# Four-layer style-modulated 1D convolution chain with blur and separate edges

A Trainium2 kernel in Tile, and a series of changes to it. Each change is traced through the code, then its result is given.

TensorE forms the modulation scales and variances, and ScalarE with Newton steps on the Vector engine turns the variances into demodulation factors. For each index q, `stage1`, `stage2` and `stage3` compose the layers' weights on TensorE into the taps `Wq`, and five products per q, each in one or more `product` calls, convolve them with combinations of the input planes held in `Ts`. `turn_of` is a software pipeline: one turn finishes q, prepares the weights and inputs of q + 1 and q + 2, and starts the weight chain of q + 4. The sequence edges take a separate path through `Xm`, `Ye`, `Ue` and `Ve`, spread over the turns by `SIDE`, `SLOTS` and `LATE`. The program enters `tc.manual_schedule()`, and the framework orders engines and slot reuse by tracking the reads and writes of every tile.

## The inputs

The reference program's inputs, by name, type and shape:

~~~text
x: float32 [128, 64, 1024]
cond_512: float32 [128, 128]
L0_cond_weights: float32 [4, 64, 64, 3]
L0_cond_biases: float32 [4, 64]
L0_cond_mod_w: float32 [4, 64, 128]
L0_cond_mod_b: float32 [4, 64]
~~~

## The kernel

This version passes the check below. Parts that the changes do not touch are left out, as marked.

~~~python
from contextlib import ExitStack
import concourse.bass as bass
import concourse.tile as tile
from concourse import mybir
from concourse._compat import with_exitstack
F32 = mybir.dt.float32
AF = mybir.ActivationFunctionType
ALU = mybir.AluOpType
PSUM = bass.MemoryType.PSUM
NL = 4
C = 64
K = 3
EPS = 1e-8
SCALE = 1.0 / float((C * K**2) ** 0.5)
BLUR2 = [x / 32.0 for x in (1.0, 6.0, 15.0, 20.0, 15.0, 6.0, 1.0)]
@with_exitstack
def kernel_body(
    ctx: ExitStack,
    tc: tile.TileContext,
    x: bass.AP,
    x_ends: bass.AP,
    params_s: bass.AP,
# ... lines 23 to 25 left out
):
    nc = tc.nc
    NP, P, NXC = x.shape
    B = 2 * NP
    NQ = B // 4
    HB = B // 2
    NT = 9
    T, Bo = slice(0, C), slice(C, P)
    HALF = (T, Bo)
    nc_v, nc_a, nc_g = nc.vector, nc.scalar, nc.gpsimd
    ctx.enter_context(tc.manual_schedule())
    const = ctx.enter_context(tc.tile_pool(name="const", bufs=1))
    setup = ctx.enter_context(tc.tile_pool(name="setup", bufs=2))
    wd_pool = ctx.enter_context(tc.tile_pool(name="wd_pool", bufs=4))
    s_pool = ctx.enter_context(tc.tile_pool(name="s_pool", bufs=4))
    r_pool = ctx.enter_context(tc.tile_pool(name="r_pool", bufs=2))
    wf_pool = ctx.enter_context(tc.tile_pool(name="wf_pool", bufs=3))
    tpool = ctx.enter_context(tc.tile_pool(name="tpool", bufs=2))
    mpool = ctx.enter_context(tc.tile_pool(name="mpool", bufs=1))
    gpool = ctx.enter_context(tc.tile_pool(name="gpool", bufs=1))
    opool = ctx.enter_context(tc.tile_pool(name="opool", bufs=2))
    ps_conv = ctx.enter_context(tc.tile_pool(name="ps_conv", bufs=2, space=PSUM))
    ps_w = ctx.enter_context(tc.tile_pool(name="ps_w", bufs=1, space=PSUM))
    ps_y = ctx.enter_context(tc.tile_pool(name="ps_y", bufs=1, space=PSUM))
    NM = 2 * C
    N1 = 16
    PS = NM + N1 + 2 * NL
    par_s = const.tile([P, PS + NM + B - N1], F32, name="par_s")
    KC = K * C
    par = const.tile([P, 8 * KC + C], F32, name="par")
# ... lines 56 to 66 left out
    def mwT(l):
        at = C * (l - 2) if l >= 2 else PS + C * l
        return par_s[:, at : at + C]
    def styT(bs):
        at = NM if bs.stop <= N1 else PS + NM - N1
        return par_s[:, at + bs.start : at + bs.stop]
    def weights(at):
        return par[:, at : at + KC].rearrange("i (k o) -> i k o", k=K)
    w1r, idn = weights(KC), par[:, 2 * KC : 2 * KC + C]
    wio = {2: weights(0), 3: weights(cuts[1]), 0: weights(cuts[2]), 1: weights(cuts[2] + KC)}
    woi = {2: weights(cuts[1] + KC), 0: weights(cuts[2] + 2 * KC), 1: weights(cuts[2] + 3 * KC)}
    NX = 2
    PL = NXC // 3
    Xs = [const.tile([P, 2, NXC], F32, name=f"X{i}") for i in range(NX)]
    def load(q, planes=slice(0, 3)):
        if q < NQ:
            at = slice(planes.start * PL, planes.stop * PL)
            for c in range(2):
                nc.sync.dma_start(Xs[q % NX][:, c, at], x[2 * q + c, :, at])
    one = const.tile([P, 1], F32, name="one")
    eps = const.tile([P, 1], F32, name="eps")
    Z = const.tile([P, 384], F32, name="Z")
    E = const.tile([P, NT, C], F32, name="E")
    w1s = const.tile([P, K + 1, K, C], F32, name="w1s")
# ... lines 91 to 96 left out
    Xe = const.tile([P, B, 8], F32, name="Xe")
    def unit(pool, name):
        if pool is ps_w:
            return [pool.tile([P, 512], F32, tag=f"u{r}", name=f"{name}_{r}") for r in range(2)]
        t = pool.tile([P, 2, 512], F32, tag="u", name=name)
        return [t[:, r, :] for r in range(2)]
    NB = 340
    Y = ps_y.tile([P, 2, 512], F32, name="Y")
    def zeros_to_y(sets, n, start=True):
        for i in range(sets):
            rows = HALF[i % 2]
            for cols in HALF:
                nc.tensor.matmul(
# ... lines 110 to 112 left out
                    start=start,
                    stop=True,
                    skip_group_check=not start,
                )
    sc, ssq, var, dm, nw = (
        const.tile([P, NL, B], F32, name=n) for n in ("sc", "ssq", "var", "dm", "nw")
    )
    wsq = const.tile([P, NL, K, C], F32, name="wsq")
    q2 = const.tile([P, NL, C], F32, name="q2")
    mbs = const.tile([P, NL], F32, name="mbs")
    def by_layer(ps, bs):
        n = bs.stop - bs.start
        return ps[:, : NL * n].rearrange("c (l b) -> c l b", l=NL)
    def mod_matmul(bs, ps, ls=range(NL)):
        for l in ls:
            for cols in HALF:
                nc.tensor.matmul(
                    by_layer(ps, bs)[cols, l], mwT(l), styT(bs), start=True, stop=True
                )
    def mod_scale(bs, src, ls):
        m = mbs[:, ls, None].to_broadcast([P, ls.stop - ls.start, bs.stop - bs.start])
        nc_v.scalar_tensor_tensor(
            sc[:, ls, bs], by_layer(src, bs)[:, ls], SCALE, m, op0=ALU.mult, op1=ALU.add
        )
    def mod_by_layer(bs, src, dst, f):
        for l in range(NL):
            nc_a.activation(
                dst[:, l, bs], by_layer(src, bs)[:, l], f, bias=mbs[:, l : l + 1], scale=SCALE
            )
    def mod_square(bs, ls=slice(0, NL)):
        nc_v.tensor_mul(ssq[:, ls, bs], sc[:, ls, bs], sc[:, ls, bs])
    def q2_sum(ls):
        nc_v.tensor_add(q2[T, ls], wsq[T, ls, 0, :], wsq[T, ls, 1, :])
        nc_v.tensor_add(q2[T, ls], q2[T, ls], wsq[T, ls, 2, :])
    def var_matmul(bs, ps, ls=range(NL), start=True):
        for l in ls:
            first = start if isinstance(start, bool) else l == start[0]
            for cols in HALF:
                nc.tensor.matmul(
# ... lines 152 to 154 left out
                    start=first,
                    stop=True,
                    skip_group_check=not first,
                )
    def var_root(bs, src, ls=slice(0, NL), dst=None, eng=nc_a):
        src = by_layer(src, bs)[:, ls]
        dst = dm[:, ls, bs] if dst is None else dst
        nc_a.activation(dst, src, AF.Abs_reciprocal_sqrt, bias=eps)
        if eng is nc_a:
            nc_a.activation(var[:, ls, bs], src, AF.Identity, bias=eps)
        else:
            eng.tensor_scalar(var[:, ls, bs], src, EPS, None, op0=ALU.add)
    d2 = const.tile([P, 16], F32, name="d2")
    n2 = const.tile([P, 16], F32, name="n2")
    def newton(v, y, n):
        nc_v.tensor_mul(n, y, v)
        nc_v.scalar_tensor_tensor(n, n, -0.5, y, op0=ALU.mult, op1=ALU.mult)
        nc_v.scalar_tensor_tensor(y, n, 1.5, y, op0=ALU.add, op1=ALU.mult)
    def first_inverse(bs, src):
        var_root(bs, src, slice(2, 3), d2[:, None], nc_v)
        newton(var[:, 2, bs], d2, n2)
    def var_newton(bs, ls=slice(0, NL)):
        newton(var[:, ls, bs], dm[:, ls, bs], nw[:, ls, bs])
    ALT, ODD, DOWN = slice(0, 4, 2), slice(1, 4, 2), (slice(3, 4), slice(1, 2))
    tA, tB, tC, t0, t0b, t0c, t3, td, tb = (
        const.tile([P, NQ, 2], F32, name=n) for n in ("tA", "tB", "tC", "t0", "t0b", "t0c", "t3", "td", "tb")
    )
    def table(eng, t, bs, upper, lower, src, mul):
        qs = slice(bs.start // 4, bs.stop // 4)
        for rows, sel in ((T, upper), (Bo, lower)):
            sel = sel if isinstance(sel, tuple) else (sel,)
            n = 2 // len(sel)
            for i, s in enumerate(sel):
                v = src.rearrange("c (q s) -> c q s", s=4)[rows, :, s]
                dst = t[rows, qs, n * i : n * (i + 1)]
                if isinstance(mul, float):
                    eng.tensor_scalar_mul(dst, v, mul)
                else:
                    m = mul.rearrange("c (q s) -> c q s", s=4)[rows, :, s]
                    eng.tensor_mul(dst, v, m)
    def table_A(bs, d):
        table(nc_v, tA, bs, slice(0, 4, 3), slice(1, 3), sc[:, 3, bs], d)
    def table_B(bs):
        table(nc_g, tB, bs, ALT, DOWN, sc[:, 2, bs], sc[:, 1, bs])
    def table_0(bs):
        table(nc_g, t0, bs, ALT, ODD, sc[:, 0, bs], 1.0)
    def table_0_kinds():
        for t, f in ((t0b, 1.0 / 3.0), (t0c, -2.0)):
            nc_g.tensor_scalar_mul(t, t0, f)
    def table_C(bs, eng=nc_g):
        table(eng, tC, bs, slice(0, 2), slice(2, 4), dm[:, 1, bs], dm[:, 0, bs])
    def table_3(bs):
        table(nc_g, t3, bs, ALT, ODD, dm[:, 3, bs], var[:, 3, bs])
        table(nc_g, td, bs, slice(0, 2), slice(2, 4), dm[:, 3, bs], 1.0)
    def table_b(bs):
        table(nc_g, tb, bs, slice(0, 2), slice(2, 4), oc[:, bs], 1.0)
    def blur_scale(ks):
        for i in ks:
            nc_a.activation(w1s[:, i], w1r, AF.Copy, scale=BLUR2[i])
    def blur_matmul(ps, ks):
# ... lines 215 to 220 left out
                    plan[r].append((b, i, j, lo))
        plan[1].reverse()
        for k in ks:
            for r, rows in enumerate(HALF):
                if k >= len(plan[r]):
                    continue
                b, i, j, lo = plan[r][k]
                for cols in HALF:
                    nc.tensor.matmul(
                        ps[r][cols, C * (i - lo) : C * (j - lo)],
                        idn[rows],
                        w1s[rows, min(b, n - 1 - b), i - b : j - b],
                        start=False,
                        stop=(k == len(plan[r]) - 1),
                        skip_group_check=True,
                    )
    def blur_copy(ps, engs):
        for r, (i, j) in enumerate(((0, 5), (5, NT))):
            dst, src = E[:, i:j].rearrange("c e i -> c (e i)"), ps[r][:, : (j - i) * C]
            if engs[r] is nc_a:
                nc_a.copy(dst, src)
            else:
                engs[r].tensor_copy(dst, src)
    w3 = wio[3]
    Wq = {}
    chain = {}
    def scaled_copy(eng, dst, src, f):
        if eng is nc_a:
            nc_a.activation(dst, src, AF.Copy, scale=f)
        else:
            eng.tensor_scalar(dst, src, f, None, op0=ALU.mult)
    w3x = const.tile([P, 5, C], F32, name="w3x")
    w2n = const.tile([P, 2, C], F32, name="w2n")
    En = const.tile([P, 4, C], F32, name="En")
    def split_weights():
        nc_g.tensor_copy(w3x[:, :K], w3)
        nc_g.tensor_add(w3x[:, K:], w3[:, : K - 1], w3[:, 1:])
        nc_g.tensor_add(w2n, woi[2][:, : K - 1], woi[2][:, 1:])
        nc_g.tensor_scalar_mul(w2n, w2n, -1.0)
    def negated_taps():
        nc_g.tensor_scalar_mul(En, E[:, 1:8:2], -1.0)
    DIRECT = 3
    def scale3(q, engs=(nc_a, nc_a)):
        wd = []
        src = w3 if q < DIRECT else w3x
        n = src.shape[1]
        for j in range(2):
            t = wd_pool.tile([P, 5, C], F32, tag="wd", name=f"wd{q}_{j}")
            scaled_copy(engs[j], t[:, :n], src, tA[:, q, j : j + 1])
            wd.append(t)
        chain[q] = wd
    def tap_matmul(ps, wd, at, n, weight, taps, first=False, last=False):
        for r, rows in enumerate(HALF):
            for c, cols in enumerate(HALF):
                nc.tensor.matmul(
                    ps[r][cols, at * C : (at + n) * C],
                    weight[rows],
                    wd[c if r == 0 else 1 - c][rows, taps],
                    start=first,
                    stop=last,
                    skip_group_check=True,
                )
    def s_tiles(q):
        t = s_pool.tile([P, 2, 8, C], F32, tag="S", name=f"S{q}")
        return [t[:, r] for r in range(2)], t
    def flat(t):
        return t.rearrange("c a o -> c (a o)")
    EVEN = slice(0, K, 2)
    plain = set()
    def stage1(q, pool=None, engs=(nc_a, nc_a), between=None):
        wd = chain[q]
        ps = unit(pool or ps_w, f"psS{q}")
        plain.add(q)
        for k in range(K):
            tap_matmul(ps, wd, k, K, woi[2][:, k, :], slice(0, K), first=k == 0, last=k == K - 1)
        if between:
            between()
        st, _ = s_tiles(q)
        for r in range(2):
            scaled_copy(engs[r], flat(st[r][:, 2:7]), ps[r][:, : 5 * C], tB[:, q, r : r + 1])
        chain[q] = st
        return ps
    def stage1_a(q, ps=None):
        ps = ps or unit(ps_w, f"psS{q}")
        wd = chain[q]
        tap_matmul(ps, wd, 3, 2, woi[2][:, 0, :], EVEN, first=True)
        tap_matmul(ps, wd, 4, 2, woi[2][:, 2, :], EVEN)
        tap_matmul(ps, wd, 2, 1, woi[2][:, 1, :], slice(1, 2))
        st, t = s_tiles(q)
        for r in range(2):
            src = ps[r][:, 2 * C : 6 * C].rearrange("c (a o) -> c a o", o=C)
            scaled_copy(nc_a, st[r][:, 0:7:2], src, tB[:, q, r : r + 1])
        chain[q] = wd, ps, st, t
    def stage1_b(q, eng=nc_v):
        wd, ps, st, t = chain[q]
        tap_matmul(ps, wd, 3, 1, w2n[:, 0, :], slice(3, 4))
        tap_matmul(ps, wd, 5, 1, w2n[:, 1, :], slice(4, 5), last=True)
        for r in range(2):
            at = slice(3, 6, 1 if eng is nc_v else 2)
            sums = blocks(ps, at)[r]
            n = sums.shape[1]
            p1 = st[r][:, 0:1, :].to_broadcast([P, n, C])
            nc_v.scalar_tensor_tensor(
                st[r][:, at, :], sums, tB[:, q, r : r + 1], p1, op0=ALU.mult, op1=ALU.add
            )
        if eng is not nc_v:
            eng.tensor_add(t[:, :, 4], t[:, :, 4], t[:, :, 0])
        chain[q] = st
        whole[q] = t
    SHARED = 5, 6
    pshare = const.tile([P, 2, 2, C], F32, name="pshare")
    whole, shared_ps = {}, {}
    later = wsq.rearrange("c l k o -> c (l k) o")
    Ed, Wd = later[:, :6], later[:, 6:8]
    def tap_differences():
        d = Ed[:, :4].rearrange("c (a b) o -> c a b o", a=2)
        for b in range(2):
            nc_g.tensor_sub(d[:, :, b], E[:, 4 * b : 4 * b + 5 : 4], E[:, 2:7:4])
        nc_g.tensor_sub(Ed[:, 4:], En[:, 1:4:2], En[:, 2:3].to_broadcast([P, 2, C]))
    def share_sums(q):
        t = whole[q]
        nc_v.tensor_add(t[:, :, 1:8:6], t[:, :, 2:4], t[:, :, 4:6])
    def chain_matmul(dst, weight, st, slots, last=False):
        for r, rows in enumerate(HALF):
            for c, cols in enumerate(HALF):
                nc.tensor.matmul(
                    dst[r][cols],
                    weight[rows],
                    st[c if r == 0 else 1 - c][rows, slots, :],
                    start=False,
                    stop=last,
                    skip_group_check=True,
                )
    def share(q, ps):
        p12, p34 = (blocks(ps, slice(i, i + 1)) for i in SHARED)
        chain_matmul(p12, E[:, 2], chain[q], slice(1, 2))
        chain_matmul(p34, E[:, 6], chain[q], slice(1, 2))
        chain_matmul(p34, En[:, 2], chain[q], slice(7, 8))
    def share_out(q, ps):
        for r, src in enumerate(blocks(ps, slice(SHARED[0], SHARED[1] + 1))):
            nc_a.copy(pshare[:, r], src)
    def share_copy(q):
        ps = unit(ps_w, f"psR{q}")
        for r in range(2):
            nc_a.copy(
                ps[r][:, 2 * C : 6 * C].rearrange("c (a b o) -> c a b o", a=2, b=2),
                pshare[:, r, :, None, :].to_broadcast([P, 2, 2, C]),
            )
        shared_ps[q] = ps
# ... lines 370 to 392 left out
    def stage2(q, pool=None, engs=(nc_a, nc_a), between=None):
        st = chain[q]
        shared = q in shared_ps
        ps = stage2_rest(q) if shared else unit(pool or ps_w, f"psR{q}")
        for n, e in enumerate(() if shared else (-2, -1, 0, 1, 2, 3, 4, 5, 6)):
            if e % 2 == 0:
# ... lines 399 to 402 left out
            for r, rows in enumerate(HALF):
                for c, cols in enumerate(HALF):
                    src = st[c if r == 0 else 1 - c]
                    nc.tensor.matmul(
# ... lines 407 to 410 left out
                        stop=(n == 8),
                        skip_group_check=True,
                    )
        if between:
            between()
        t = r_pool.tile([P, 2, 10, C], F32, tag="R", name=f"R{q}")
# ... lines 417 to 420 left out
    TAPS = slice(0, 9, 3), slice(1, 9, 3), slice(2, 9, 3)
    def tap(kind, g):
        return K * g + kind
    def new_w(q):
        Wq[q] = (
            wf_pool.tile([P, 9, 2, C], F32, tag="Wf", name=f"Wf{q}"),
            wf_pool.tile([P, 3, K, 2, C], F32, tag="H", name=f"H{q}"),
        )
    def tap_shares():
        nc_g.tensor_sub(Wd[:, 0], woi[0][:, 0, :], woi[0][:, 1, :])
        nc_g.tensor_sub(Wd[:, 1], woi[0][:, 2, :], woi[0][:, 1, :])
    def blocks(ps, at):
        return [b.rearrange("c (a o) -> c a o", o=C)[:, at, :] for b in ps]
    def same_row(dst, weight, t, slots, first=False, last=False):
        for r, rows in enumerate(HALF):
            for c, cols in enumerate(HALF):
                nc.tensor.matmul(
# ... lines 438 to 441 left out
                    stop=last,
                    skip_group_check=True,
                )
    def w_by_group(q, r):
        return Wq[q][0][:, :, r].rearrange("c (g k) o -> c g k o", k=K)
    def stage3_out(q, ps, kinds, engs=(nc_a, nc_a)):
        for r in range(2):
# ... lines 449 to 451 left out
            scaled_copy(engs[r], dst, src, t0[:, q, r : r + 1])
    def r_sums(q, eng):
        t = chain[q]
        for r in (slice(0, 2),) if eng is nc_v else PAIR:
            eng.tensor_add(t[:, r, 7:10], t[:, r, 0:6:2], t[:, r, 1:7:2])
    shared_w = {}
    def stage3_b(q, ps, ahead):
        new_w(q)
        t = chain[q]
        plan = (
            (slice(3, 4), w0s[1][:, 2, :], slice(5, 6)),
            (slice(3, 4), w0s[1][:, 1, :], slice(6, 7)),
            (slice(4, 5), w0s[2][:, 2, :], slice(6, 7)),
            (slice(0, 3), woi[0][:, 1, :], slice(7, 10)),
        )
        for i, (at, weight, slots) in enumerate(plan):
            if ahead and i == len(plan) - 1:
                share(ahead, ps)
            same_row(blocks(ps, at), weight, t, slots, i == 0, i == len(plan) - 1)
        pw = shared_w[q] = unit(ps_w, f"psW{q}")
        same_row(blocks(pw, slice(0, 1)), woi[0][:, 0, :], t, slice(0, 1))
        for r in range(2):
            src = ps[r][:, : K * C].rearrange("c (a o) -> c a o", o=C)
# ... lines 475 to 480 left out
    def stage3_a(q):
        t, pw = chain[q], shared_w.pop(q)
        plan = (
            (slice(1, 6, 2), Wd[:, 0], slice(1, 6, 2)),
            (slice(2, 7, 2), Wd[:, 1], slice(0, 5, 2)),
            (slice(2, 7, 2), woi[0][:, 0, :], slice(2, 7, 2)),
            (slice(3, 6, 2), woi[0][:, 2, :], slice(1, 4, 2)),
        )
        for i, (at, weight, slots) in enumerate(plan):
# ... lines 490 to 494 left out
    def stage3(q, part, pool=None, engs=(nc_a, nc_a)):
        t = chain[q]
        ps = unit(pool or ps_w, f"psW{q}_{part}")
        if part == 0:
            new_w(q)
        kinds = ((0, 1), (2,))[part]
        n = 0
        for i, kind in enumerate(kinds):
            for k in range(K):
                gs = [g for g in range(K) if 0 <= K * g + kind - k < 7]
                lo, m = gs[0], len(gs)
                first = K * lo + kind - k
                n += 1
                step = len(kinds)
                at = slice(i + step * lo, i + step * (lo + m - 1) + 1, step)
                same_row(
                    blocks(ps, at),
                    w0s[kind][:, k, :],
                    t,
                    slice(first, first + K * (m - 1) + 1, K),
                    n == 1,
                    n == K * len(kinds),
                )
        stage3_out(q, ps, kinds, engs)
        return ps
    def identity(q):
        for r in range(2):
            nc_a.activation(x3[:, r], idn3, AF.Copy, scale=t3[:, q, r : r + 1])
    def residual(q, made):
        W = Wq[q][0]
# ... lines 525 to 531 left out
    def sum_of(out, x, f, y, op=ALU.add):
        nc_v.scalar_tensor_tensor(out, x, f, y, op0=ALU.mult, op1=op)
    def taps(q):
        W, H_ = Wq[q]
        merged = (*(W[:, i] for i in TAPS), *(H_[:, i] for i in range(3)))
        return [t.rearrange("c g r o -> c g (r o)") for t in merged]
# ... lines 538 to 543 left out
    def combine_b(q, steps=range(3)):
        a, b, c, h1, h2, h3 = taps(q)
        plan = (h2, c, -0.5, a), (h1, b, -3.0, h2, ALU.subtract), (h2, h2, -1.0 / 3.0, b)
        for i in steps:
            sum_of(*plan[i])
    NJ = NB + 2
    Ts = {}
    Gs = {}
    A = {}
    SLOT = {0: ("T04", 0), 4: ("T04", 1), 1: ("T12", 0), 2: ("T12", 1), 3: ("T3", 0)}
    BOTH_PAIRS = slice(0, 2)
    PAIR = slice(0, 1), slice(1, 2)
    def plane(buf, i, pairs=BOTH_PAIRS):
        at = PL * (2 - i) if i < 3 else PL * 2 + 1
        return buf[:, pairs, at : at + NJ]
    def t_tile(q, tag):
        if (q, tag) not in Ts:
            Ts[q, tag] = tpool.tile([P, 2, 1 + (tag != "T3"), PL], F32, tag=tag, name=f"{tag}_{q}")
        return Ts[q, tag]
    def g_tile(q):
        if q not in Gs:
            Gs[q] = gpool.tile([P, 2, 3 * PL], F32, tag="G", name=f"G{q}")
        return Xs[q % NX], Gs[q]
    def in3(q, pairs=BOTH_PAIRS):
        if q < NQ:
            X, t = Xs[q % NX], t_tile(q, "T3")
            nc_v.tensor_sub(t[:, pairs, 0, :NJ], plane(X, 3, pairs), plane(X, 1, pairs))
    def in_g01(q, pairs=BOTH_PAIRS):
        if q < NQ:
            X, g = g_tile(q)
            sum_of(g[:, pairs, PL:], X[:, pairs, : 2 * PL], 0.5, X[:, pairs, PL:], ALU.subtract)
    def in_g2(q, pairs=BOTH_PAIRS):
        if q < NQ:
            X, g = g_tile(q)
            sum_of(plane(g, 2, pairs), plane(X, 3, pairs), 0.5, plane(X, 2, pairs), ALU.subtract)
    def in1(q, eng):
        if q < NQ:
            t, g = t_tile(q, "T12"), Gs[q]
            eng.tensor_add(t[:, :, 0, :NJ], plane(g, 2), plane(g, 1))
    def in2(q, eng):
        if q < NQ:
            t, g = t_tile(q, "T12"), Gs[q]
            eng.tensor_sub(t[:, :, 1, :NJ], plane(g, 2), plane(g, 1))
    def in04(q, pairs=BOTH_PAIRS):
        if q < NQ:
            t, g = t_tile(q, "T04"), Gs[q]
            a, b = g[:, pairs, :NJ], g[:, pairs, 2 * PL : 2 * PL + NJ]
            both = lambda v, step: bass.AP(
                v.tensor, v.offset, [*(list(d) for d in v.ap[:-1]), [step, 2], [1, NJ]]
            )
            nc_v.tensor_sub(t[:, pairs, :, :NJ], both(a, PL), both(b, 1))
    def product(q, m, ps, groups=range(K)):
        W, H_ = Wq[q]
        tag, i = SLOT[m]
        for g in groups:
            for s, rows in enumerate(HALF):
                for c, cols in enumerate(HALF):
# ... lines 601 to 604 left out
                    nc.tensor.matmul(
                        ps[s][cols, :NB],
                        w,
                        Ts[q, tag][rows, c, i, g : g + NB],
                        start=(g == 0 and m == 3),
                        stop=(g == K - 1),
                        skip_group_check=True,
                    )
    def m_tile(tag, q, bufs=1):
        return mpool.tile([P, 2, NB], F32, tag=tag, name=f"{tag}_{q}", bufs=bufs)
    m3c, y1w = {}, {}
    def parts(q):
        if isinstance(A[q], list):
            return [(slice(s, s + 1), A[q][s][:, None, :NB]) for s in range(2)]
        return [(slice(0, 2), A[q][:, :, :NB])]
    def banks(q):
        return A[q] if isinstance(A[q], list) else [A[q][:, s] for s in range(2)]
    Y_banks = [Y[:, s] for s in range(2)]
    def open_a(q):
        A[q] = ps_conv.tile([P, 2, 512], F32, tag="u", name=f"psA{q}")
        return banks(q)
    def conv3(q, pool=None):
        if pool:
            A[q] = unit(pool, f"psA{q}")
        elif q not in A:
            open_a(q)
        product(q, 3, banks(q))
    def copy_m3(q):
        m3c[q] = m_tile("m3", q)
        for s, a in parts(q):
            nc_a.copy(m3c[q][:, s], a)
    def conv1(q, *groups):
        product(q, 1, banks(q), groups or range(K))
    def sum1(q):
        y1w[q] = m_tile("y1", q, 2)
        for s, a in parts(q):
            sum_of(y1w[q][:, s], a, 2.0, m3c[q][:, s])
    def conv2(q, *groups):
        product(q, 2, banks(q), groups or range(K))
    def sum2(q, steps=(0, 1), wide=True):
        if 0 in steps:
            m3 = m3c.pop(q)
# ... lines 647 to 651 left out
    def conv4(q, *groups):
        product(q, 4, Y_banks, groups or range(K))
    def conv0(q, *groups):
        product(q, 0, banks(q), groups)
    os = {}
    def output(q, i, s, eng=nc_a):
        if q not in os:
            os[q] = opool.tile([P, 2, K, NB], F32, tag="o", name=f"o{q}")
        d3, add = td[:, q, s : s + 1], tb[:, q, s : s + 1]
        src = (banks(q)[s][:, :NB], y1w[q][:, s], Y[:, s, :NB])[i]
        dst = os[q][:, s, i]
        if eng is nc_a:
            nc_a.activation(dst, src, AF.Identity, bias=add, scale=d3)
        else:
            eng.tensor_scalar(dst, src, d3, add, op0=ALU.mult, op1=ALU.add)
    def store(q, s, planes=slice(0, K), queue=nc.sync):
        queue.dma_start(
            out[q, :, s, planes.start * NB : planes.stop * NB],
            os[q][:, s, planes].rearrange("c i j -> c (i j)"),
        )
    raw = const.tile([P, 512], F32, name="raw")
    WIDE = 6
    ends_ps = {}
    def slot(matmuls, n, ps, wide=WIDE):
        matmuls(ps)
        ends_ps[0] = ps, max(n, wide)
    def last(i, n, j):
        ps, w = ends_ps[0]
        return ps[i][:, : n * w].rearrange("c (b j) -> c b j", b=n)[:, :, :j]
    a1, b1s, c0f, c2f, Da, oc = (
        const.tile([P, B], F32, name=n) for n in ("a1", "b1s", "c0f", "c2f", "Da", "oc")
    )
    wsum = const.tile([P, 3, C], F32, name="wsum")
    cc = [const.tile([P, B], F32, name=f"cc{l}") for l in range(2)]
    def weight_sums(*layers):
        for i in layers:
            w = (woi[1], wio[2], wio[3])[i]
            nc_g.tensor_add(wsum[:, i, :], w[:, 0, :], w[:, 1, :])
            nc_g.tensor_add(wsum[:, i, :], wsum[:, i, :], w[:, 2, :])
    w0s = [woi[0]] + [const.tile([P, K, C], F32, name=f"w0s{i}") for i in range(2)]
    idn3 = const.tile([P, C], F32, name="idn3")
    x3 = const.tile([P, 2, C], F32, name="x3")
    def scaled_weights():
        for t, f in zip(w0s[1:], (1.0 / 3.0, -2.0)):
            nc_g.tensor_scalar_mul(t, woi[0], f)
        nc_g.tensor_scalar_mul(idn3, idn, 1.0 / 3.0)
    def vector_a1(bs):
        nc_g.tensor_mul(a1[:, bs], sc[:, 2, bs], sc[:, 1, bs])
    def vector_Da(bs):
        nc_g.tensor_mul(Da[:, bs], sc[:, 3, bs], dm[:, 2, bs])
    def with_bias(dst, v, l, bs):
        n = bs.stop - bs.start
        nc_g.tensor_mul(dst[:, bs], v[:, bs], bb[:, l : l + 1].to_broadcast([P, n]))
    def vector_c0(bs):
        with_bias(c0f, dm[:, 1], 0, bs)
    def vector_b1(bs):
        with_bias(b1s, sc[:, 2], 1, bs)
    def vector_c2(bs):
        with_bias(c2f, sc[:, 3], 2, bs)
    def const_matmul(l, bs, ps):
        src = c0f if l == 0 else cc[l - 1]
        for cols in HALF:
            nc.tensor.matmul(
                ps[cols, : bs.stop - bs.start], wsum[T, l, :], src[T, bs], start=True, stop=True
            )
    def const_of(l, bs):
        n = bs.stop - bs.start
        at = NB + 4 + l * n
        return Y[:, 0, at : at + n]
    def var_of(bs):
        return Y[:, 0, NB + 4 + 3 * (bs.stop - bs.start) :]
    def const_first(l, bs):
        src = c0f if l == 0 else cc[l - 1]
        for cols in HALF:
            nc.tensor.matmul(
# ... lines 727 to 729 left out
                start=False,
                stop=True,
                skip_group_check=True,
            )
    def const_rest(l, bs, src):
# ... lines 735 to 744 left out
    Xm = const.tile([P, B, 8], F32, name="Xm")
    Xs0 = [Xm[:, :HB], Xm[:, HB:]]
    a0, c0, a2, c2 = (const.tile([P, HB], F32, name=n) for n in ("a0", "c0", "a2", "c2"))
    g1 = const.tile([P, 6, C], F32, name="g1")
    Ye = [const.tile([P, HB, 8], F32, name=f"Ye{s}") for s in range(2)]
    Ue = [const.tile([P, HB, 11], F32, name=f"Ue{s}") for s in range(2)]
    Ve = [const.tile([P, HB, 12], F32, name=f"Ve{s}") for s in range(2)]
    Oe = const.tile([P, B, 3], F32, name="Oe")
# ... lines 753 to 763 left out
    def spread(t, n):
        return t[:, :, None].to_broadcast([P, t.shape[1], n])
    def blurred(g, src, k1, k3, part):
        for b, f in list(enumerate((k1, k3, k3, k1)))[2 * part : 2 * part + 2]:
            dst = g[:, b : b + K, :]
            nc_v.scalar_tensor_tensor(dst, src, f, dst, op0=ALU.mult, op1=ALU.add)
    def setup_x(h):
        bs = slice(h * HB, (h + 1) * HB)
        nc_v.tensor_tensor(Xm[:, bs], Xe[:, bs], spread(sc[:, 0, bs], 8), op=ALU.mult)
    def setup0():
        for rows, bs in ((T, slice(0, HB)), (Bo, slice(HB, B))):
            nc_v.tensor_mul(a0[rows], dm[rows, 1, bs], dm[rows, 0, bs])
            nc_v.tensor_copy(c0[rows], c0f[rows, bs])
    def setup1(part):
        blurred(g1, woi[1], 0.25, 0.75, part)
    def setup3():
        for rows, bs in ((T, slice(0, HB)), (Bo, slice(HB, B))):
            nc_v.tensor_copy(a2[rows], Da[rows, bs])
            nc_v.tensor_copy(c2[rows], c2f[rows, bs])
    def ends_matmul(ps, n, taps, weight, moving, wide=WIDE):
        for i in reversed(range(taps)):
# ... lines 785 to 787 left out
            for r, rows in enumerate(HALF):
                for c, cols in enumerate(HALF):
                    dst = ps[r][cols, : HB * w].rearrange("c (b j) -> c b j", j=w)
                    nc.tensor.matmul(
# ... lines 792 to 795 left out
                        stop=(i == 0),
                        skip_group_check=True,
                    )
    def ends0(ps):
        ends_matmul(
            ps, 6, K, lambda i, r, c: wio[0][:, i, :], lambda i, r, c, m: Xs0[c][:, :, i : i + m]
        )
    def rest0():
        for s in range(2):
            dst = Ye[s][:, :, 1:7]
            nc_v.tensor_tensor(dst, last(s, HB, 6), spread(a0, 6), op=ALU.mult)
    def add0(s):
        dst = Ye[s][:, :, 1:7]
        nc_v.tensor_tensor(dst, dst, spread(c0, 6), op=ALU.add)
    def ends1(part):
        n = 5 - part
        def weight(i, r, c):
            return g1[:, 2 * i + (part if c == 0 else 1 - part), :]
        def moving(i, r, c, m):
            col = 2 - i + (c + part if c else 0)
            return Ye[c][:, :, col : col + m]
        return lambda ps: ends_matmul(ps, n, K, weight, moving)
# ... lines 818 to 844 left out
    def rest2():
        for s in range(2):
            dst = Ve[s][:, :, 2:10]
            nc_v.tensor_tensor(dst, last(s, HB, 8), spread(a2, 8), op=ALU.mult)
    def add2(s):
        dst = Ve[s][:, :, 2:10]
        nc_v.tensor_tensor(dst, dst, spread(c2, 8), op=ALU.add)
    def blur_side(s, part):
        at = (2 * s, 0, 0)[part]
        src = (Ve[s], Ue[s], Ve[s])[part][:, :, at : at + 10 - part]
        dst = (Ue[s], Ve[s], Ue[s])[part][:, :, : 9 - part]
        nc_v.tensor_tensor(dst, src[:, :, :-1], src[:, :, 1:], op=ALU.add)
# ... lines 857 to 882 left out
    PART = slice(0, 16), slice(16, 32), slice(32, B)
    pm = [unit(ps_conv, f"psM{i}") for i in range(2)]
    BOTH = nc_a, nc_v
    LATER = slice(PART[0].stop, B)
# ... lines 887 to 920 left out
    def rest_of_var():
        var_matmul(first, pm[0][1], (0, 1, 3))
        mod_matmul(LATER, pm[1][1], (0, 1))
    stage1(0, None, BOTH, rest_of_var)
    in_g01(0, PAIR[0])
    scale3(1)
    scale3(2)
    def rest_of_scales():
        var_root(first, pm[0][1], eng=nc_v)
        var_newton(first)
        table_C(first, nc_v)
# ... lines 932 to 937 left out
    stage1(1, ps_conv)
    in_g01(0, PAIR[1])
    in3(0)
    nc_v.memset(Xs[1][:, :, 0:1], 0.0)
    load(1)
    stage3(0, 0, None, BOTH)
    stage3(0, 1, ps_conv, BOTH)
    const_first(0, first)
    stage1(2)
    combine_a(0)
    const_rest(0, first, const_of(0, first))
    in_g2(0)
    load(NX)
    split_weights()
    in1(0, nc_v)
    combine_b(0)
    in2(0, nc_v)
    stage2(1, ps_conv)
    conv3(0)
    copy_m3(0)
    const_first(1, first)
    const_rest(1, first, const_of(1, first))
    in3(1)
    stage3(1, 0)
    mod_by_layer(LATER, raw, sc, AF.Identity)
    conv1(0)
    const_first(2, first)
    sum1(0)
    in04(0)
    const_rest(2, first, const_of(2, first))
    table_b(first)
    for of in (table_B, vector_a1, table_0, vector_b1, vector_c2):
        of(PART[1])
    negated_taps()
    stage3(1, 1)
    mod_by_layer(LATER, raw, ssq, AF.Square)
    scale3(3)
    conv2(0)
    REST = PART[2]
    SLOTS = {
        10: (ends0, 6, rest0),
        14: (ends1(0), 5, lambda: rest1(0)),
        15: (ends1(1), 4, lambda: rest1(1)),
        19: (ends2, 8, rest2),
    }
    def high(n):
        return Y[:, 1, NB + 4 : NB + 4 + n]
    SMALL = {
        1: (0, PART[1]),
        2: (1, PART[1]),
        3: (2, PART[1]),
        4: (0, REST),
        5: (1, REST),
        6: (2, REST),
    }
    def small(q):
        l, bs = SMALL[q]
        dst = high(bs.stop - bs.start)
        src = c0f if l == 0 else cc[l - 1]
        for cols in HALF:
            nc.tensor.matmul(
                dst[cols], wsum[T, l, :], src[T, bs], start=False, stop=True, skip_group_check=True
            )
    def small_rest(q):
        l, bs = SMALL[q]
        const_rest(l, bs, high(bs.stop - bs.start))
    def layers(i, j):
        return REST, slice(i, j)
    EXTRA = {
# ... lines 1007 to 1018 left out
    TABLES = {
# ... lines 1020 to 1023 left out
    SIDE = {
        4: lambda: var_newton(*layers(3, 4)),
        5: lambda: small_rest(4),
        6: lambda: small_rest(5),
        7: lambda: (small_rest(6), table_b(REST)),
        8: lambda: setup_x(0),
        9: lambda: setup_x(1),
        10: setup0,
        11: lambda: add0(0),
        12: lambda: add0(1),
        13: lambda: setup1(0),
        15: setup3,
        16: lambda: rest1_bias(0),
        17: lambda: rest1_bias(1),
        18: lambda: (rest1_edges(0), rest1_edges(1)),
        20: lambda: add2(0),
        21: lambda: add2(1),
        22: lambda: blur_side(0, 0),
        23: lambda: blur_side(1, 0),
        24: lambda: blur_side(0, 1),
        25: lambda: blur_side(1, 1),
        26: lambda: blur_side(0, 2),
        27: lambda: blur_side(1, 2),
    }
    LATE = {13: lambda: setup1(1)}
    def extra(*at):
        EXTRA.get(at, lambda: None)()
    def side(work, q):
        work.get(q, lambda: None)()
    AHEAD = 3
    FIRST = AHEAD + 1
    def sharing(q):
        return FIRST < q < NQ - 4
    def late(q):
        return AHEAD <= q < NQ - 2
    def outputs(q, i):
        for r in range(2):
            output(q, i, r)
            if late(q):
                store(q, r, slice(i, i + 1))
    def early_turn(q):
        n, c, s = q + 1, q + 2, q + 3 + (q >= AHEAD)
        twice = q == AHEAD
        if q == 1:
            nc.sync.dma_start(Xe, x_ends)
        stage2(c)
        sum2(q, wide=False)
        if q == 0:
            in_g01(n)
        if q == 1:
            in_g2(n)
            load(n + NX)
        combine_a(n)
        combine_b(n)
        if q == 0:
            in_g2(n)
            load(n + NX)
        conv4(q)
        if q == 0:
            var_matmul(PART[1], var_of(PART[1]), start=False)
            var_root(PART[1], var_of(PART[1]))
            var_newton(PART[1])
            table_A(PART[1], dm[:, 2, PART[1]])
# ... lines 1087 to 1106 left out
        if q > 1:
            in_g01(c)
        stage3(c, 1)
        conv0(q, 0)
# ... lines 1111 to 1121 left out
        if q > 1:
            in_g2(c)
            if not late(q):
                load(c + NX)
        extra(q, 1)
# ... lines 1127 to 1129 left out
        if q == 1:
            in_g01(c)
        conv0(q, 1)
        if twice:
# ... lines 1134 to 1142 left out
        if q == 0:
            in_g01(c)
        if q == 1:
            in_g2(c)
            load(c + NX)
        if q:
# ... lines 1149 to 1157 left out
    def turn_of(q):
        n, c, s = q + 1, q + 2, q + 4
        entry = q == FIRST
        stage2(c)
        if not entry:
            identity(n)
            if s < NQ:
                scale3(s)
        if entry:
            sum2(q, wide=False)
            conv4(q)
            combine_a(n)
            r_sums(c, nc_v)
        else:
            conv2(q)
            r_sums(c, nc_g)
            sum2(q)
            in2(n, nc_g)
        side(TABLES, q)
        for i in range(3):
            load(c + 1, slice(i, i + 1))
        stage3_b(c, open_a(n), c + 1 if sharing(q) else 0)
        if entry:
            conv0(q, 0, 1)
        else:
            combine_a(n, True)
            conv4(q)
        stage3_a(c)
        combine_b(n)
        conv3(n)
        copy_m3(n)
        if entry:
            outputs(q, 2)
        else:
            conv0(q, 0)
        if s < NQ:
            stage1_a(s)
        if not entry:
            outputs(q, 2)
        in04(n)
        in_g2(c)
        if not entry:
            in_g01(c)
        side(SIDE, q)
        if q in SMALL:
            l, bs = SMALL[q]
            nc_v.memset(high(bs.stop - bs.start), 0.0)
        conv0(q, *((2,) if entry else (1, 2)))
        if entry:
            conv1(n, 0, 1)
            outputs(q, 1)
        if s < NQ:
            stage1_b(s)
        if sharing(q + 1):
            share_sums(s)
        if entry:
            in_g01(c)
        if sharing(q):
            share_copy(c + 1)
        if not entry:
            outputs(q, 1)
        outputs(q, 0)
        if q in SLOTS:
            matmuls, width, rest = SLOTS[q]
            conv1(n, 0, 1)
            slot(matmuls, width, Y_banks)
            rest()
        if s == NQ:
            slot(ends3, 3, unit(ps_w, "psE"), 3)
            rest3()
        if q in SMALL:
            small(q)
        conv1(n, *((2,) if entry or q in SLOTS else range(K)))
        sum1(n)
        in3(c)
        side(LATE, q)
        if s == NQ:
            in04(c)
        in1(c, nc_g)
    for q in range(FIRST):
        early_turn(q)
    for q in range(FIRST, NQ - 3):
        turn_of(q)
    q, n, c = NQ - 3, NQ - 2, NQ - 1
    stage2(c)
    conv2(q)
    in2(n, nc_g)
    stage3(c, 0)
    sum2(q, (0,), False)
    combine_a(n)
    sum2(q, (1,))
    conv4(q)
    combine_b(n)
    conv3(n)
    outputs(q, 2)
    copy_m3(n)
    in_g01(c)
    in_g2(c)
    in3(c)
    stage3(c, 1)
    conv0(q, 0)
    conv1(n)
    outputs(q, 1)
    sum1(n)
    combine_a(c)
    combine_b(c, (0,))
    conv0(q, 1, 2)
# ... lines 1265 to 1299 left out
    conv4(q)
    for i, (eng, queue) in enumerate(zip(BOTH, (nc.sync, nc_a))):
        output(q, 2, i, eng)
        store(q, i, slice(2, K), queue)
    conv0(q, *range(K))
    for i, (eng, queue) in enumerate(zip(BOTH, (nc_a, nc.sync))):
        output(q, 0, i, eng)
        store(q, i, slice(0, 1), queue)
def kernel(x, cond_512, L0_cond_weights, L0_cond_biases, L0_cond_mod_w, L0_cond_mod_b):
# ... lines 1309 to 1315 left out
    B, _, L = x.shape
# ... lines 1317 to 1320 left out
    NBL = 170
    PL = 2 * NBL + 4
# ... lines 1323 to 1364 left out
    for name, a in ins.items():
        a = np.ascontiguousarray(a)
        arrays[f"in_{name}"] = a
        args.append(
            nc.dram_tensor(f"in_{name}", a.shape, mybir.dt.from_np(a.dtype), kind="ExternalInput").ap()
        )
    for i, shape in enumerate(([B // 4, 2 * C, 2, 6 * NBL], [2 * C, B * 3])):
        args.append(nc.dram_tensor(f"out_{i}", shape, F32, kind="ExternalOutput").ap())
# ... lines 1373 to 1381 left out
~~~

## The check

Each version is built for the chip and then run in the instruction-level simulator with its race detector on. The run must end, and the outputs must be finite and agree with the reference within bounds. A version can fail by a data race (a PSUM bank conflict among them), a semaphore race, a deadlock, NaN or inf, wrong values, a read of memory that it has not written, or a refusal by the build. The simulator fills memory that was never written with NaN and refuses most reads of bytes that still belong to an earlier tile. Tile gives a tile its slot at its first write; tiles of one tag take their slots in the order in which the code first writes them, while other ready work may be reordered; a deadlock over slots is found when the kernel is built.

## Change 1, to the kernel above

~~~diff
--- before.py
+++ after.py
@@ -249,14 +249,18 @@
             nc_a.activation(dst, src, AF.Copy, scale=f)
         else:
             eng.tensor_scalar(dst, src, f, None, op0=ALU.mult)
-    w3x = const.tile([P, 5, C], F32, name="w3x")
+    w3x = const.tile([P, 6, C], F32, name="w3x")
     w2n = const.tile([P, 2, C], F32, name="w2n")
     En = const.tile([P, 4, C], F32, name="En")
     def split_weights():
         nc_g.tensor_copy(w3x[:, :K], w3)
-        nc_g.tensor_add(w3x[:, K:], w3[:, : K - 1], w3[:, 1:])
+        nc_g.tensor_add(w3x[:, K : K + 2], w3[:, : K - 1], w3[:, 1:])
         nc_g.tensor_add(w2n, woi[2][:, : K - 1], woi[2][:, 1:])
         nc_g.tensor_scalar_mul(w2n, w2n, -1.0)
+    w2o = const.tile([P, C], F32, name="w2o")
+    def outer_taps():
+        nc_g.tensor_add(w3x[:, K + 2], w3[:, 0], w3[:, 2])
+        nc_g.tensor_add(w2o, woi[2][:, 0], woi[2][:, 2])
     def negated_taps():
         nc_g.tensor_scalar_mul(En, E[:, 1:8:2], -1.0)
     DIRECT = 3
@@ -265,7 +269,7 @@
         src = w3 if q < DIRECT else w3x
         n = src.shape[1]
         for j in range(2):
-            t = wd_pool.tile([P, 5, C], F32, tag="wd", name=f"wd{q}_{j}")
+            t = wd_pool.tile([P, 6, C], F32, tag="wd", name=f"wd{q}_{j}")
             scaled_copy(engs[j], t[:, :n], src, tA[:, q, j : j + 1])
             wd.append(t)
         chain[q] = wd
@@ -303,9 +307,10 @@
     def stage1_a(q, ps=None):
         ps = ps or unit(ps_w, f"psS{q}")
         wd = chain[q]
-        tap_matmul(ps, wd, 3, 2, woi[2][:, 0, :], EVEN, first=True)
-        tap_matmul(ps, wd, 4, 2, woi[2][:, 2, :], EVEN)
-        tap_matmul(ps, wd, 2, 1, woi[2][:, 1, :], slice(1, 2))
+        for n, k in enumerate((1, 0, 2)):
+            at = (3, 2, 5)[k]
+            tap_matmul(ps, wd, at, 1, woi[2][:, k, :], slice(k, k + 1), first=n == 0)
+        tap_matmul(ps, wd, 4, 1, w2o, slice(5, 6))
         st, t = s_tiles(q)
         for r in range(2):
             src = ps[r][:, 2 * C : 6 * C].rearrange("c (a o) -> c a o", o=C)
@@ -324,7 +329,11 @@
                 st[r][:, at, :], sums, tB[:, q, r : r + 1], p1, op0=ALU.mult, op1=ALU.add
             )
         if eng is not nc_v:
-            eng.tensor_add(t[:, :, 4], t[:, :, 4], t[:, :, 0])
+            eng.tensor_sub(t[:, :, 1:8:6], t[:, :, 0:5:4], t[:, :, 2:7:4])
+            eng.tensor_add(t[:, :, 4], t[:, :, 1], t[:, :, 7])
+        else:
+            nc_g.tensor_add(t[:, :, 1], t[:, :, 2], t[:, :, 6])
+            nc_g.tensor_sub(t[:, :, 4], t[:, :, 4], t[:, :, 1])
         chain[q] = st
         whole[q] = t
     SHARED = 5, 6
@@ -968,6 +977,7 @@
     table_b(first)
     for of in (table_B, vector_a1, table_0, vector_b1, vector_c2):
         of(PART[1])
+    outer_taps()
     negated_taps()
     stage3(1, 1)
     mod_by_layer(LATER, raw, ssq, AF.Square)
@@ -1052,6 +1062,7 @@
         work.get(q, lambda: None)()
     AHEAD = 3
     FIRST = AHEAD + 1
+    SPREAD = 8
     def sharing(q):
         return FIRST < q < NQ - 4
     def late(q):
@@ -1198,7 +1209,8 @@
         in_g2(c)
         if not entry:
             in_g01(c)
-        side(SIDE, q)
+        if q < SPREAD or q in SLOTS:
+            side(SIDE, q)
         if q in SMALL:
             l, bs = SMALL[q]
             nc_v.memset(high(bs.stop - bs.start), 0.0)
@@ -1230,6 +1242,8 @@
         conv1(n, *((2,) if entry or q in SLOTS else range(K)))
         sum1(n)
         in3(c)
+        if q >= SPREAD and q not in SLOTS:
+            side(SIDE, q)
         side(LATE, q)
         if s == NQ:
             in04(c)
~~~

The change forms the middle product of `stage1_a` from summed outer taps in `w2o` and a sixth row of `w3x`, corrects slot 4 in `stage1_b`, and moves some `SIDE` work later. Two things are to be checked: whether slot 4 of `S` ends with the same sum before `share_sums` reuses slots 1 and 7, and whether `outer_taps` writes its row before `scale3` reads it.

Write W0 to W2 for the taps of `woi[2]` and x0 to x2 for rows 0 to 2 of `wd`. `stage1_a` opens block 2 with W1x1 under `first=n == 0`. The PSUM page of the Trainium skill says such a start clears the bits of the whole bank in the written quadrants, so blocks 3, 5 and 4 overwrite with W0x0, W2x2 and (W0+W2)(x0+x2). Slots 0, 2, 4 and 6 take blocks 2, 3, 4 and 5.

With `eng` as `nc_v`, slot 4 becomes block 4 plus slot 0. Slot 1 takes slots 2 + 6, and subtracting it leaves W0x2 + W1x1 + W2x0. The other branch adds (slot 0 - slot 2) and (slot 4 - slot 6), the same sum. `share_sums(s)` comes after `stage1_b(s)` and then overwrites slots 1 and 7.

`split_weights()` fills rows 0 to 4 of `w3x` and `outer_taps()` fills row 5. Both precede `scale3(3)`, the first call with q not below `DIRECT`, so all six copied rows are written. The two `SIDE` conditions are complementary, so each entry runs once. In the turns that defer an entry, no line between its two places touches the edge tiles, so its readers still see its result.

Verdict: it passes the check.

Result: the version passed the check.

## Change 2, to the kernel above

~~~diff
--- before.py
+++ after.py
@@ -1052,6 +1052,7 @@
         work.get(q, lambda: None)()
     AHEAD = 3
     FIRST = AHEAD + 1
+    SPREAD = 8
     def sharing(q):
         return FIRST < q < NQ - 4
     def late(q):
@@ -1195,23 +1196,25 @@
         if not entry:
             outputs(q, 2)
         in04(n)
-        in_g2(c)
-        if not entry:
-            in_g01(c)
-        side(SIDE, q)
+        if entry:
+            in_g2(c)
+        if q < SPREAD or q in SLOTS:
+            side(SIDE, q)
         if q in SMALL:
             l, bs = SMALL[q]
             nc_v.memset(high(bs.stop - bs.start), 0.0)
+        if not entry:
+            in_g01(c)
         conv0(q, *((2,) if entry else (1, 2)))
         if entry:
             conv1(n, 0, 1)
             outputs(q, 1)
         if s < NQ:
             stage1_b(s)
-        if sharing(q + 1):
-            share_sums(s)
         if entry:
             in_g01(c)
+        else:
+            in_g2(c)
         if sharing(q):
             share_copy(c + 1)
         if not entry:
@@ -1230,6 +1233,10 @@
         conv1(n, *((2,) if entry or q in SLOTS else range(K)))
         sum1(n)
         in3(c)
+        if sharing(q + 1):
+            share_sums(s)
+        if q >= SPREAD and q not in SLOTS:
+            side(SIDE, q)
         side(LATE, q)
         if s == NQ:
             in04(c)
~~~

The change moves `in_g01`, `in_g2` and `share_sums` later in `turn_of`, and runs some `SIDE` entries after `in3`. Two things are to be checked: whether both parts of `Gs[c]` are first written after the last read of `Gs[n]` and before `in1(c)`, and whether slots 1 and 7 of `S` are filled before `share` reads them.

`gpool` has `bufs=1`, so `Gs[c]` takes the slot of `Gs[n]`. In a turn other than the entry, `in1(n, nc_g)` was issued in the turn before, and `in2(n, nc_g)` and `in04(n)` come earlier in this one. The first write of `Gs[c]` is `in_g01(c)` after the `high` memset, or `in_g2(c)` at entry; both stand behind `in04(n)`. `in_g01` fills columns from `PL` on and `in_g2` the first `NJ`. Both calls precede `in1(c, nc_g)`, and also `in04(c)` when `s == NQ`. `Xs[c % NX]` is reloaded only in the next turn.

`share_sums(s)` reads slots 2 to 5, which `stage1_a(s)` and `stage1_b(s)` fill earlier in the turn, and writes slots 1 and 7. `share` reads tile s = q + 4 from `stage3_b` in turn q + 1, where `c + 1` is q + 4. The guard `sharing(q + 1)` here equals `sharing(q)` there, so every shared tile has its sums first.

The two `SIDE` conditions are complementary, so each entry still runs once. In the turns that defer an entry, no line between its two places touches the edge tiles, so its readers still see its result.

Verdict: it passes the check.

Result: the version passed the check.

## Change 3, on top of change 2

~~~diff
--- before.py
+++ after.py
@@ -1196,25 +1196,24 @@
         if not entry:
             outputs(q, 2)
         in04(n)
-        if entry:
-            in_g2(c)
+        in_g2(c)
+        if not entry:
+            in_g01(c)
         if q < SPREAD or q in SLOTS:
             side(SIDE, q)
         if q in SMALL:
             l, bs = SMALL[q]
             nc_v.memset(high(bs.stop - bs.start), 0.0)
-        if not entry:
-            in_g01(c)
         conv0(q, *((2,) if entry else (1, 2)))
         if entry:
             conv1(n, 0, 1)
             outputs(q, 1)
         if s < NQ:
             stage1_b(s)
+        if sharing(q + 1):
+            share_sums(s)
         if entry:
             in_g01(c)
-        else:
-            in_g2(c)
         if sharing(q):
             share_copy(c + 1)
         if not entry:
@@ -1233,8 +1232,6 @@
         conv1(n, *((2,) if entry or q in SLOTS else range(K)))
         sum1(n)
         in3(c)
-        if sharing(q + 1):
-            share_sums(s)
         if q >= SPREAD and q not in SLOTS:
             side(SIDE, q)
         side(LATE, q)
~~~

The change puts `in_g2`, `in_g01` and `share_sums` back in their earlier places in `turn_of` and keeps the later run of some `SIDE` entries. Two things are to be checked: whether each deferred `SIDE` entry still precedes the `SLOTS` or `LATE` work that reads its result, and whether `Gs[c]` is first written only after `in04(n)` has read `Gs[n]`.

From turn 8 on, `SIDE` entries outside turns 10, 14, 15 and 19 run after `in3(c)`. `setup_x` in turns 8 and 9 fills `Xm`, which `ends0` reads in turn 10. `add0` in turns 11 and 12 completes `Ye`, and `setup1(0)` in turn 13 adds to `g1`; `ends1` reads both in turns 14 and 15. In turn 13 `side(LATE, q)` stands directly behind the deferred call, so `setup1(1)` still adds second. `rest1_bias` and `rest1_edges` in turns 16 to 18 precede slot 19. `add2` and `blur_side` in turns 20 to 27 follow `rest2` in their old order. `setup0` and `setup3`, in turns 10 and 15, keep the early place. Every deferred entry precedes its `SLOTS` or `LATE` reader, and the last `blur_side` precedes `ends3`, which runs in the turn with `s == NQ`, turn 28 for a batch of 128.

`gpool` has one slot for tag "G". `in04(n)` reads `Gs[n]`, and the next line, `in_g2(c)`, is the first write of `Gs[c]` in entry and other turns alike. `in_g01(c)` follows it, so all readers of `Gs[n]` stand before the slot changes owner.

Verdict: it passes the check.

Result: the version passed the check.

## Change 4, to the kernel above

~~~diff
--- before.py
+++ after.py
@@ -1052,6 +1052,7 @@
         work.get(q, lambda: None)()
     AHEAD = 3
     FIRST = AHEAD + 1
+    SPREAD = 8
     def sharing(q):
         return FIRST < q < NQ - 4
     def late(q):
@@ -1230,6 +1231,8 @@
         conv1(n, *((2,) if entry or q in SLOTS else range(K)))
         sum1(n)
         in3(c)
+        if q >= SPREAD and q not in SLOTS:
+            side(SIDE, q)
         side(LATE, q)
         if s == NQ:
             in04(c)
~~~

The change defines `SPREAD` and adds a call of `side(SIDE, q)` after `in3(c)` for turns from `SPREAD` on that are not in `SLOTS`. Two things are to be checked: whether the `SIDE` entries of each turn leave `Ye`, `Ve`, `Ue` and `Xm` with the contributions due exactly once, and whether the added call writes nothing that a pending reader still needs.

The earlier `side(SIDE, q)` behind `in_g01(c)` has no condition. From turn 8 on, every turn outside 10, 14, 15 and 19 therefore makes the call twice. `setup_x` recomputes `Xm` from `Xe` and `sc`, and `blur_side` writes a buffer other than its source, so repeating those gives the same bytes.

`add0(s)` is different: `dst` is both input and output. `rest0` leaves the product with `a0` in `Ye` in turn 10; turn 11 then adds `c0` to `Ye[0]` twice, and turn 12 does so for `Ye[1]`. In turn 13 `setup1(0)` accumulates 0.25 and 0.75 of `woi[1]` into `g1` twice, making 0.5 and 1.5, while `setup1(1)` adds its 0.75 and 0.25 once. Turns 20 and 21 add `c2` to `Ve` twice.

The second place opens no race: the added writes are tracked against readers, and `ends1(0)` comes a turn later. It reads `Ye` carrying two biases and `g1` with unequal halves. The edge path then carries these sums through `Ue` and `Ve`, so the output's edge columns are wrong.

Verdict: it gives wrong values.

Result: the version gave wrong values.

~~~text
output 0 (128, 64, 1024): relative error 2.676e-02 (under 2e-2 is asked for); farthest at (104, 0, 2): 6.203648090362549 for 3.380521059036255
~~~

## Change 5, to the kernel above

~~~diff
--- before.py
+++ after.py
@@ -324,7 +324,11 @@
                 st[r][:, at, :], sums, tB[:, q, r : r + 1], p1, op0=ALU.mult, op1=ALU.add
             )
         if eng is not nc_v:
-            eng.tensor_add(t[:, :, 4], t[:, :, 4], t[:, :, 0])
+            eng.tensor_sub(t[:, :, 1:8:6], t[:, :, 0:5:4], t[:, :, 2:7:4])
+            eng.tensor_add(t[:, :, 4], t[:, :, 1], t[:, :, 7])
+        else:
+            nc_g.tensor_add(t[:, :, 1], t[:, :, 2], t[:, :, 6])
+            nc_g.tensor_sub(t[:, :, 4], t[:, :, 4], t[:, :, 1])
         chain[q] = st
         whole[q] = t
     SHARED = 5, 6
~~~

The change replaces the end of `stage1_b` with arithmetic that subtracts slots 2 and 6 of `S` from slot 4, using slots 1 and 7 for intermediate values. Two things are to be checked: whether block 4 of `ps` as `stage1_a` builds it contains the products subtracted, and whether slots 1 and 7 hold what `share` needs when it reads them.

Write W0 to W2 for the taps of `woi[2]` and x0 to x2 for rows 0 to 2 of `wd`. The first call in `stage1_a` puts W0x0 in block 3 and W0x2 in block 4, from `EVEN` rows 0 and 2. The second adds W2x0 to block 4 and puts W2x2 in block 5; the third puts W1x1 in block 2. Block 4 is W0x2 + W2x0 and contains neither W0x0 nor W2x2. The copy places blocks 2, 3, 4 and 5, times `tB`, in slots 0, 2, 4 and 6.

In `turn_of`, `stage1_b(s)` runs with `nc_v`. Slot 4 becomes block 4 plus slot 0, that is W0x2 + W1x1 + W2x0, already the whole middle product. The new lines put W0x0 + W2x2 in slot 1 and subtract it from slot 4. The other branch subtracts the same two products.

Slots 1 and 7 as scratch do no harm, since `share_sums(s)` rewrites both before `share` reads them. But it forms slot 1 as slot 2 plus the damaged slot 4, and `share` multiplies `E[:, 2]` and `E[:, 6]` with it. The composed taps are wrong.

Verdict: it gives wrong values.

Result: the version gave wrong values.

~~~text
output 0 (128, 64, 1024): relative error 2.417e-01 (under 2e-2 is asked for); farthest at (101, 57, 623): -2.260568618774414 for 0.7919766306877136
~~~

## Change 6, to the kernel above

~~~diff
--- before.py
+++ after.py
@@ -1052,6 +1052,7 @@
         work.get(q, lambda: None)()
     AHEAD = 3
     FIRST = AHEAD + 1
+    SPREAD = 8
     def sharing(q):
         return FIRST < q < NQ - 4
     def late(q):
@@ -1202,6 +1203,8 @@
         if q in SMALL:
             l, bs = SMALL[q]
             nc_v.memset(high(bs.stop - bs.start), 0.0)
+        if not entry:
+            in_g01(c)
         conv0(q, *((2,) if entry else (1, 2)))
         if entry:
             conv1(n, 0, 1)
~~~

The change defines `SPREAD` and adds a second call of `in_g01(c)` before `conv0` in turns other than the entry turn. Two things are to be checked: whether `Xs[c % NX]` holds the same data at both calls so that `Gs[c]` receives the same values, and whether the second write of `Gs[c]` is ordered against all its readers.

`load(c + 1, slice(i, i + 1))` is the only load in `turn_of`. With `NX = 2` it writes the other buffer, `Xs[(c + 1) % NX]`. Between the two calls of `in_g01(c)` stand only `side(SIDE, q)` and the memset of `high`, which lies in `Y`. Neither touches `Xs` or `Gs`. Each call computes `X[:, pairs, : 2 * PL]` times 0.5 minus `X[:, pairs, PL:]` and writes `g[:, pairs, PL:]`, whose source is a different tile. The second call therefore stores the same values over the first.

`g_tile(c)` finds `Gs[c]` present and returns it, so no second tile asks for the single slot of `gpool`. `in_g2` wrote the first `NJ` = 342 columns, below `PL`, and is not disturbed. The readers of `Gs[c]` come later: `in04(c)` at `s == NQ`, `in1(c, nc_g)` at the end of the turn, and `in2` and `in04` of the next turn. Both writes precede them in the code, and the tracked dependency makes the GpSimd reads wait for the second one.

Verdict: it passes the check.

Result: the version passed the check.

## Change 7, on top of change 1

~~~diff
--- before.py
+++ after.py
@@ -1242,7 +1242,7 @@
         conv1(n, *((2,) if entry or q in SLOTS else range(K)))
         sum1(n)
         in3(c)
-        if q >= SPREAD and q not in SLOTS:
+        if q >= SPREAD:
             side(SIDE, q)
         side(LATE, q)
         if s == NQ:
~~~

The change drops the `q not in SLOTS` condition from the later call of `side(SIDE, q)`, so turns 10 and 15 make that call as well as the earlier one. Two things are to be checked: whether `setup0` and `setup3` write the same values at each call, and whether `rest0` and later readers see complete `a0`, `c0`, `a2` and `c2` despite the second writes.

The turns of `SLOTS` are 10, 14, 15 and 19. `SIDE` has entries for 10 and 15 alone among them, and for 14 and 19 `work.get` returns an empty function. So `setup0` runs twice in turn 10 and `setup3` twice in turn 15. They write `a0` and `c0` from `dm` and `c0f`, and `a2` and `c2` from `Da` and `c2f`, never from their own outputs. `side(TABLES, q)` stands before both calls, and the convolutions, `stage1_b`, outputs and slot work between them, as far as printed, write none of these sources. The second run stores the same values.

`rest0` in turn 10 stands between the calls and reads `a0` after the first has filled rows `T` and `Bo` over all `HB` columns. The second write is on the same engine and tracked against that read, and rewrites equal bytes. `c0` is read by `add0` in turns 11 and 12, `a2` by `rest2` in turn 19, and `c2` by `add2` in turns 20 and 21, each after both writes. Every reader sees complete tiles.

Verdict: it passes the check.

Result: the version passed the check.
